# A change to a kernel

A Trainium2 kernel in raw Bass. Each change is traced through the code before it is run; then its result is given, and at the end why.

## The inputs

From the reference program:

~~~python
kernel_name = 'mk_adaln_d1_jaxref_r8_888ff4'
~~~

The reference program's inputs, by name, type and shape:

~~~text
L0_attn_x: float32 [1, 2048, 256]
L0_attn_rms_w: float32 [256]
L0_attn_wq: float32 [256, 256]
L0_attn_wk: float32 [256, 64]
L0_attn_wv: float32 [256, 64]
L0_attn_wo: float32 [256, 256]
L0_ffn_gate_weight: float32 [16, 256]
L0_ffn_e_score_correction_bias: float32 [16]
L0_ffn_gate_w: float32 [16, 128, 256]
L0_ffn_up_w: float32 [16, 128, 256]
L0_ffn_down_w: float32 [16, 256, 128]
L0_ffn_sh_gate_w: float32 [256, 256]
L0_ffn_sh_up_w: float32 [256, 256]
L0_ffn_sh_down_w: float32 [256, 256]
L0_c: float32 [1, 256]
L0_wmod: float32 [256, 1536]
~~~

## The kernel

This version passes the check below. Parts that the changes do not touch are left out, as marked.

~~~python
from contextlib import ExitStack
import concourse.bass as bass
from concourse import mybir
F32 = mybir.dt.float32
F32R = mybir.dt.float32r
BF16 = mybir.dt.bfloat16
ALU = mybir.AluOpType
ACT = mybir.ActivationFunctionType
AX = mybir.AxisListType
P = 128
S = 2048
D = 256
KD = D // P
NH, NKV, HD = 16, 4, 16
WINDOW = 64
NQK = NH + NKV
QKV = (NH + 2 * NKV) * HD
NT = S // P
KEYS = P + WINDOW
BLK = 64
NPAIR = NH // 2
SLOT = 64
NE, TOPK, NGRP, TOPG, EPG = 16, 4, 4, 2, 4
ROUTED_SCALE = 2.5
F = 128
NF = NE + 2
CH = 512
# ... lines 28 to 30 left out
WCOLS = NF * GU + NF * D
WCH = WCOLS // NT
DOWN0 = NF * GU
NEG = -3.0e38
SCALE = HD ** -0.5
LN_EPS, RMS_EPS = 1e-5, 1e-6
C_ID, C_COS, C_SIN, C_TRI, C_NHALF = 0, P, P + NT * HD, P + 2 * NT * HD, P + 2 * NT * HD + 16
NCF = C_NHALF + 1
# ... lines 39 to 46 stand in the diff
    def __add__(self, k):
        return Tile(self.m, self.d + k)
    def times(self, per, extra=0):
        return self.m * (2 * per) + (per * self.d + extra)
    def half(self, per, extra=0):
        return self.m * per + (per * (self.d // 2) + extra)
    def static(self):
        return isinstance(self.m, int)
    def index(self):
        return self.times(1)
def bc(ap, at, n):
    dims = [list(x) for x in ap.ap]
    dims.insert(at, [0, n])
    return bass.AP(ap.tensor, ap.offset, dims)
def build(nc, x, wqkv, wo, rms_w, gate_weight, bias, wbig, c, wmod, cf, cb, out):
    x1_dram = nc.dram_tensor("x1_scratch", (S, D), F32, kind="Internal").ap()
    with ExitStack() as ctx:
        def sb(name, shape, dt=F32):
            return ctx.enter_context(nc.sbuf_tensor(name, shape, dt))
        def sem(name):
            return ctx.enter_context(nc.semaphore(name))
        banks = [ctx.enter_context(nc.psum_tensor(f"bank{i}", [P, 512], F32)) for i in range(8)]
# ... lines 69 to 71 left out
        wqkv_s = sb("wqkv_s", [P, KD, QKV])
        wo_s = sb("wo_s", [P, KD, D])
# ... lines 74 to 77 left out
        cb_s = sb("cb_s", [P, NCB], BF16)
        mod_rows = sb("mod_rows", [P, 2, D])
        mod_cols = sb("mod_cols", [P, 6])
        silu_c = sb("silu_c", [P, 4, KD])
        c_wide = sb("c_wide", [P, KD, P])
        h2_hi = sb("h2_hi", [P, KD, S], F32R)
        h2_lo = sb("h2_lo", [P, KD, S], F32R)
        xs = sb("xs", [P, 4, D])
        x1_o = sb("x1_o", [P, 2, D])
        scratch = sb("scratch", [P, 3072])
        qt = sb("qt", [P, 2, NPAIR, P], F32R)
        kt = sb("kt", [P, 2, NKV, KEYS], F32R)
        qs = sb("qs", [P, NH, SLOT])
        ks = sb("ks", [P, 2 * NKV, SLOT])
        xv = sb("xv", [P, 2 * KD * KEYS + 4 * NKV * (HD + 1)])
        xnt = xv[:, 0:2 * KD * KEYS].rearrange("p (s k t) -> p s k t", s=2, k=KD)
        vv = xv[:, 2 * KD * KEYS:].rearrange("p (s w g d) -> p s w g d", s=2, w=2, g=NKV)
        rt = sb("rt", [P, 7, D])
        logits = sb("logits", [P, NT, NE])
        wt = xv[:, 0:S // 2].bitcast(BF16)
        stat = sb("stat", [P, 2, 6])
        mv = sb("mv", [P, 2, 2])
        tiny = sb("tiny", [P, 8])
        mx = sb("mx", [P, 2, NPAIR])
        ms = sb("ms", [P, 2, 2, NPAIR])
        cb_stage = rt[:, 0:3, :].rearrange("p a b -> p (a b)")[:, 0:NCB]
        rden = sb("rden", [P, NH])
        gtmp = w_stage[:, 0:NT * 28]
        ident = cf_s[:, C_ID:C_ID + P]
        identb = cb_s[:, B_ID:B_ID + P]
        pt = [scratch[:, 512 * i:512 * i + 512] for i in range(2)]
        rope_a = scratch[:, 1024:1344]
        rope_b = scratch[:, 1344:1664]
        rope_o = scratch[:, 1664:1984]
        mt = sb("mt", [4 * NPAIR, P], F32R)
        z, h, xn, attn, attnt, z2, h32 = (rt[:, i, :] for i in range(7))
        xa = [xs[:, 0, :], xs[:, 1, :]]
        xb = [xs[:, 2, :], xs[:, 3, :]]
        ve, rstd, ssq, msq, rrms, ve2, rstd2 = (tiny[:, i:i + 1] for i in range(7))
        nhalf = cf_s[:, C_NHALF:C_NHALF + 1]
# ... lines 118 to 125 left out
        s_xa = [sem("xa_loaded0"), sem("xa_loaded1")]
        s_xb = [sem("xb_loaded0"), sem("xb_loaded1")]
        s_st = sem("ln1_stats")
        s_ag = sem("ln1_aggregated")
        s_ve = sem("ln1_variance")
# ... lines 131 to 137 left out
        s_xn = sem("xn_ready")
        s_xtr = sem("xn_transposed")
        s_xnt = sem("xnt_ready")
        s_proj = sem("projected")
        s_v = sem("v_ready")
        s_ra = sem("rope_products")
        s_ro = sem("rope_done")
        s_qkhi = sem("qk_high")
        s_qklo = sem("qk_low")
        s_qktr = sem("qk_transposed")
        s_qkt = sem("qkt_ready")
        s_sc = sem("scores_for_max")
        s_mxr = sem("max_read")
        s_ms = sem("max_parts")
        s_mtr = sem("max_transposed")
        s_mt = sem("max_rows_ready")
        s_md = sem("max_rows_placed")
        s_ts = sem("scores_transposed")
        s_ex = sem("probs_ready")
        s_pv = sem("weighted_values")
        s_rd = sem("denominator_inverted")
        s_at = sem("attn_ready")
        s_atr = sem("attn_transposed")
        s_att = sem("attnt_ready")
        s_wo = sem("attn_projected")
        s_x1 = sem("x1_ready")
        s_x1s = [sem("x1_stored0"), sem("x1_stored1")]
        s_st2 = sem("ln2_stats")
        s_ag2 = sem("ln2_aggregated")
        s_ve2 = sem("ln2_variance")
        s_rstd2 = sem("ln2_rstd")
        s_z2 = sem("z2_ready")
        s_z2tr = sem("z2_transposed")
        s_h32 = sem("h2_ready")
        s_h2hi = sem("h2_high")
        s_h2lo = sem("h2_low")
        s_lg = sem("logits_product")
        s_lgr = sem("logits_read")
# ... lines 176 to 198 left out
        BK_G, BK_U, BK_Y, BK_WB, BK_YT = 0, 2, 4, 6, 6
# ... lines 200 to 209 left out
        ks2 = bass.AP(ks[:].tensor, ks[:].offset, [list(ks[:].ap[0]), [2 * SLOT, NKV], [2 * HD, 4], [1, HD]]).bitcast(F32R)
# ... lines 211 to 222 left out
        def live(j, lag):
            return j is None or 0 <= j - lag < NT
        def after(j, lag, back=1):
            return j is None or j - lag - back >= 0
        def ring(u):
            return banks[BK_RING + u % 4]
        @block.sync
        def _(sp):
            sp.dma_start(cf_s[:], cf).then_inc(s_const, 16)
            sp.dma_start(cb_stage, cb).then_inc(s_const, 16)
            sp.dma_start(silu_c[:, 0, :], c).then_inc(s_const, 16)
            sp.dma_start(xa[0], x[0:P, :]).then_inc(s_xa[0], 16)
            for k in range(KD):
                sp.dma_start(wmod_s[:, k, :], wmod[P * k:P * (k + 1), :]).then_inc(s_wmod, 16)
            sp.dma_start(wqkv_s[:], wqkv.rearrange("(k p) n -> p k n", p=P)).then_inc(s_small, 16)
            sp.dma_start(wo_s[:], wo.rearrange("(k p) n -> p k n", p=P)).then_inc(s_small, 16)
            sp.dma_start(gw_s[:], gate_weight.rearrange("(k p) n -> p k n", p=P)).then_inc(s_small, 16)
            sp.dma_start(rms_s[:], rms_w).then_inc(s_small, 16)
            sp.dma_start(bias_s[:], bc(bias.rearrange("(o n) -> o n", o=1)[0, :], 0, P)).then_inc(s_small, 16)
            def body(t, j):
                if live(j, 0) and j != 0:
# ... lines 244 to 249 stand in the diff
                    sp.dma_start(w_stage[:], wbig[bass.ds(t.index(), 1), :, :].rearrange("o p n -> (o p) n")).then_inc(s_wl, 16)
                n = t + (-2)
                if live(j, 2):
                    if after(j, 2, 2):
                        sp.wait_ge(s_x1, n.times(1, -1))
                    sp.dma_start(xb[n.par], x[bass.ds(n.times(P), P), :]).then_inc(s_xb[n.par], 16)
                    sp.wait_ge(s_mt, n.times(1, 1))
                    for hf in range(2):
                        for part in range(2):
# ... lines 259 to 268 stand in the diff
            for pr in range(2):
                sp.sem_inc(s_out[pr], 16)
            with sp.Fori(0, NC) as ci:
                sp.wait_ge(s_fin, ci * 2 + 2)
                sp.dma_start(xs[:], x1_dram[bass.ds(ci * CH, CH), :].rearrange("(t p) d -> p t d", p=P)).then_inc(s_x1l, 16)
                for pr in range(2):
                    sp.wait_ge(s_fin, ci * 2 + (pr + 3))
                    sp.dma_start(out[bass.ds(ci * CH + 2 * P * pr, 2 * P), :].rearrange("(t p) d -> p t d", p=P),
                                 ytok(pr)).then_inc(s_out[pr], 16)
            for pr in range(2):
                sp.wait_ge(s_out[pr], 16 * NC + 16)
        @block.gpsimd
        def _(pool):
            g = nc.gpsimd
            pool.wait_ge(s_const, 48)
            def body(t, j):
# ... lines 285 to 291 stand in the diff
                        pool.wait_ge(s_su, SETUP_STEPS)
                    if after(j, 0):
                        pool.wait_ge(s_xn, t.times(1))
# ... lines 295 to 303 stand in the diff
                    o = rope_o.rearrange("p (n d) -> p n d", d=HD)
                    if after(j, 1):
                        pool.wait_ge(s_qktr, n.times(3))
                    g.tensor_tensor(qs[:, :, 2 * HD:3 * HD].bitcast(F32R), o[:, 0:NH, :], qs[:, :, 0:HD], ALU.subtract).then_inc(s_qklo, 1)
                    g.tensor_tensor(k4[:, :, :, HD:2 * HD].bitcast(F32R), bc(o[:, NH:NQK, :], 2, 2), k4[:, :, :, 0:HD], ALU.subtract).then_inc(s_qklo, 1)
                if live(j, 0):
                    pool.wait_ge(s_msq, t.times(1, 1))
                    g.tensor_tensor(rrms, msq, nhalf, ALU.pow).then_inc(s_rrms, 1)
                    pool.wait_ge(s_whi, t.times(1, 1))
                    pool.wait_ge(s_const, 48)
                    at = t.times(WCH)
                    g.tensor_tensor(w_lo[:, bass.ds(at, WCH)], w_stage[:], w_hi[:, bass.ds(at, WCH)].bitcast(F32), ALU.subtract).then_inc(s_wlo, 1)
            turns(pool, body)
        @block.vector
        def _(dve):
# ... lines 319 to 343 left out
            def gate(g, mag, sgn, to):
# ... lines 345 to 347 left out
                chain(v.tensor_scalar(sgn, g, 0.0, 2.0, ALU.is_ge, ALU.mult))
                return v.scalar_tensor_tensor(to, sgn, -1.0, mag, ALU.add, ALU.mult)
            chain(gate(banks[5][:, 0:D], attn, attnt, z2))
            chain(gate(mod_cols[:, 4:6], tiny[:, 0:2], tiny[:, 2:4], mod_cols[:, 4:6]))
            dve.wait_ge(s_small, 80)
            chain(v.tensor_tensor(wo_s[:], wo_s[:], bc(z2, 1, KD), ALU.mult))
            for k in range(KD):
# ... lines 355 to 435 stand in the diff
                    src = banks[BK_PROJ][:, 0:NQK * HD].rearrange("p (n d) -> p n d", d=HD)
                    sw = bass.AP(src.tensor, src.offset + 1, [list(src.ap[0]), [HD, NQK], [2, HD // 2], [-1, 2]])
                    cos = bc(cf_s[:, bass.ds(n.times(HD, C_COS), HD)], 1, NQK)
# ... lines 439 to 467 stand in the diff
            ex, sc, ch, mk, rep, wgt, tmp = (rt[:, i, :] for i in range(7))
            step[0] = 0
            def link(ins):
                chain(ins, s_r)
            dve.wait_ge(s_rexp, 1)
            dve.wait_ge(s_wlo, NT)
            link(v.tensor_scalar(tmp, ex, 1.0, None, ALU.add))
            link(v.reciprocal(sc, tmp))
            link(v.tensor_tensor(E3(ch), E3(sc), bc(bias_s[:], 1, NT), ALU.add))
            c4 = G4(ch)
            prs = gtmp[:, 0:NT * 24].rearrange("p (t g s) -> p t g s", g=NGRP, s=6)
            v.tensor_tensor(prs[:, :, :, 0:3], c4[:, :, :, 0:3], c4[:, :, :, 1:4], ALU.add)
            v.tensor_tensor(prs[:, :, :, 3:5], c4[:, :, :, 0:2], c4[:, :, :, 2:4], ALU.add)
            link(v.tensor_tensor(prs[:, :, :, 5:6], c4[:, :, :, 0:1], c4[:, :, :, 3:4], ALU.add))
            gs = gtmp[:, NT * 24:NT * 28].rearrange("p (t g) -> p t g", g=NGRP)
            link(v.tensor_reduce(gs, prs, AX.X, ALU.max))
# ... lines 484 to 513 left out
            parts = w_parts
# ... lines 515 to 545 left out
            with dve.Fori(0, NC) as ci:
# ... lines 547 to 551 left out
                for pr in range(2):
# ... lines 553 to 556 left out
                    v.tensor_tensor(ytok(pr), banks[BK_YT + pr][:].rearrange("p (t d) -> p t d", t=2),
                                    xs[:, 2 * pr:2 * pr + 2, :], ALU.add).then_inc(s_fin, 1)
        @block.scalar
        def _(act):
            a = nc.scalar
            act.wait_ge(s_const, 48)
            a.activation(silu_c[:, 1, :], silu_c[:, 0, :], ACT.Exp, scale=-1.0).then_inc(s_su_act, 1)
# ... lines 564 to 585 stand in the diff
                    if after(j, 1, 2):
                        act.wait_ge(s_proj, n.times(1, -1))
                    a.activation(xnt[:, n.par, :, WINDOW:KEYS], banks[BK_T][:, 0:D].rearrange("p (k t) -> p k t", k=KD),
# ... lines 589 to 605 stand in the diff
                n = t + (-2)
                if live(j, 2):
                    act.wait_ge(s_mtr, n.times(1, 1))
                    if after(j, 2):
                        act.wait_ge(s_md, n.times(64))
                    a.activation(mt[:], banks[BK_S][0:4 * NPAIR, 0:P], ACT.Copy).then_inc(s_mt, 1)
                n = t + (-1)
                if live(j, 1):
                    act.wait_ge(s_ra, n.times(2, 2))
                    if j == 1:
                        act.wait_ge(s_ones, 9)
                    if after(j, 1, 2):
                        act.wait_ge(s_pv, n.times(4, -4))
# ... lines 619 to 637 stand in the diff
            act.sem_inc(s_sl, 2)
            act.sem_inc(s_yt, 2)
            with act.Fori(0, NC) as ci:
                for i in range(NF + 1):
                    nn = ci * NF + i
                    if i >= 1:
                        act.wait_ge(s_a, nn + 2)
                        act.wait_ge(s_afree, nn)
                        a.activation(a_hi[(i - 1) % 2], aa[(i - 1) % 2], ACT.Copy).then_inc(s_ahi, 1)
                    if i < NF:
                        act.wait_ge(s_g, nn + 1)
                        act.wait_ge(s_a, nn + 1)
                        a.activation(sl[i % 2], banks[BK_G + i % 2][:], ACT.Silu).then_inc(s_sl, 1)
                for k in range(KD):
                    act.wait_ge(s_afree, ci * NF + (NF + 2))
                    a.activation(yt[:, k, :], banks[BK_Y + k][:], ACT.Copy, scale=mod_cols[:, 4 + k:5 + k]).then_inc(s_yt, 1)
        @block.tensor
        def _(pe):
            mm = nc.tensor.matmul
            tr = nc.tensor.transpose
            pe.wait_ge(s_su, 4)
            pe.wait_ge(s_wmod, 16 * KD)
            for bank, lo_, n_ in ((4, 0, 2 * D), (5, 2 * D, D)):
                for k in range(KD):
                    mm(banks[bank][:, 0:n_], c_wide[:, k, :], wmod_s[:, k, lo_:lo_ + n_], start=(k == 0), stop=(k == KD - 1))
            for i in range(6):
                for k in range(KD):
                    last = mm(banks[6][:, i:i + 1], wmod_s[:, k, 3 * D + P * i:3 * D + P * (i + 1)], silu_c[:, 1, k:k + 1],
                              start=(k == 0), stop=(k == KD - 1))
            last.then_inc(s_modp, 1)
# ... lines 668 to 712 stand in the diff
            def values(n, i):
                b2, hf = i // 2, i % 2
                pe.wait_ge(s_ex, n.times(4, i + 1))
                if i == 0:
                    pe.wait_ge(s_v, n.times(1, 1))
                for p_ in range(NPAIR):
                    h_ = 2 * p_ + hf
# ... lines 720 to 728 stand in the diff
                        src = qs[:, 2 * p_:2 * p_ + 2, :].rearrange("p a b -> p (a b)")
                    else:
                        src = ks[:, 2 * a_:2 * a_ + 2, :].rearrange("p a b -> p (a b)")
# ... lines 732 to 821 stand in the diff
            def three(bank, whi, wlo, rhi, rlo, start, stop):
                mm(bank, whi, rhi, start=start, stop=False)
                mm(bank, whi, rlo, start=False, stop=False)
                return mm(bank, wlo, rhi, start=False, stop=stop)
            pe.sem_inc(s_afree, 2)
            pe.wait_ge(s_h2lo, NT)
            pe.wait_ge(s_wlo, NT)
            pe.wait_ge(s_lgr, NT)
            pe.wait_ge(s_x1, NT)
            pe.wait_ge(s_v, NT)
            def spread(ci, i):
                pe.wait_ge(s_wsl, ci * NE + (i - 1))
# ... lines 834 to 837 left out
            def gate_up(ci, i):
                nn = ci * NF + i
                for which, bank, sf, sd in ((0, BK_G, s_sl, s_g), (1, BK_U, s_a, s_u)):
                    pe.wait_ge(sf, nn + 1)
                    for k in range(KD):
                        whi, wlo = wmat(i * GU + (2 * k + which) * F, F)
                        last = three(banks[bank + i % 2][:], whi, wlo, h2_hi[:, k, bass.ds(ci * CH, CH)],
                                     h2_lo[:, k, bass.ds(ci * CH, CH)], k == 0, k == KD - 1)
                    last.then_inc(sd, 1)
            def down(ci, i):
                nn = ci * NF + i
                pe.wait_ge(s_alo, nn + 1)
                for k in range(KD):
                    whi, wlo = wmat(DOWN0 + i * D + P * k, P)
                    last = three(banks[BK_Y + k][:], whi, wlo, a_hi[i % 2], a_lo[i % 2], i == 0, i == NF - 1)
# ... lines 853 to 864 left out
            def finish(ci):
                for pr in range(2):
# ... lines 867 to 869 left out
                    for tt in range(2):
                        for k in range(KD):
                            c0 = (2 * pr + tt) * P
                            last = tr(banks[BK_YT + pr][:, D * tt + P * k:D * tt + P * (k + 1)], yt[:, k, c0:c0 + P], ident)
# ... lines 874 to 945 left out
~~~

## The check

Each version is built for the chip and then run in the instruction-level simulator with its race detector on. The run must end, and the outputs must be finite and agree with the reference within bounds. A version can fail by a data race, a semaphore race, a deadlock, NaN or inf, wrong values, a read of memory that it has not written, or a refusal by the build. The simulator fills memory that was never written with NaN and refuses most reads of bytes that still belong to an earlier tile.

## Change 1, to the kernel above

~~~diff
--- before.py
+++ after.py
@@ -39,8 +39,10 @@
 B_ID, B_MQ, B_MQ0, B_MT, B_MT0, B_SEL = 0, P, P + KEYS, P + 2 * KEYS, P + 2 * KEYS + BLK, P + 2 * KEYS + 2 * BLK
 NCB = B_SEL + NE
 BK_T, BK_PROJ, BK_S, BK_PV, BK_RING = 0, 1, 2, 3, 4
-T_USE = [8, 9, 11, 13]
-TR_USE = [10, 12, 14]
+USES = "Q0 Q1 K2 T0 T1 M0 M1 T2 M2 M3 T3 M4 M5 M6 M7".split()
+TR_USE = [USES.index(u) for u in ("Q0", "Q1", "K2")]
+MAX_USE = [USES.index(f"M{i}") for i in range(NPAIR)]
+T_USE = [USES.index(f"T{i}") for i in range(4)]
 class Tile:
     def __init__(self, m, d):
         self.m, self.d, self.par = m, d, d % 2
@@ -244,6 +246,10 @@
                     if after(j, 0, 2):
                         sp.wait_ge(s_z, t.times(1, -1))
                     sp.dma_start(xa[t.par], x[bass.ds(t.times(P), P), :]).then_inc(s_xa[t.par], 16)
+                n = t + (-4)
+                if live(j, 4):
+                    sp.wait_ge(s_x1, n.times(1, 1))
+                    sp.dma_start(x1_dram[bass.ds(n.times(P), P), :], x1_o[:, n.par, :]).then_inc(s_x1s[n.par], 16)
                 if live(j, 0):
                     if after(j, 0):
                         sp.wait_ge(s_wlo, t.times(1))
@@ -259,10 +265,6 @@
                             r = (2 * hf + part) * NPAIR
                             row = 64 * hf + 3 * HD + part
                             sp.dma_start(qt[row:row + 1, n.par, :, :].bitcast(F32), mt[r:r + NPAIR, :].bitcast(F32)).then_inc(s_md, 16)
-                n = t + (-3)
-                if live(j, 3):
-                    sp.wait_ge(s_x1, n.times(1, 1))
-                    sp.dma_start(x1_dram[bass.ds(n.times(P), P), :], x1_o[:, n.par, :]).then_inc(s_x1s[n.par], 16)
             turns(sp, body)
             for par in range(2):
                 sp.wait_ge(s_x1s[par], 16 * NT // 2)
@@ -285,7 +287,10 @@
                 if live(j, 0):
                     pool.wait_ge(s_ve, t.times(1, 1))
                     g.tensor_tensor(rstd, ve, nhalf, ALU.pow).then_inc(s_rstd, 1)
-                n = t + (-3)
+                n = t + (-4)
+                if live(j, 4):
+                    pool.wait_ge(s_ve2, n.times(1, 1))
+                    g.tensor_tensor(rstd2, ve2, nhalf, ALU.pow).then_inc(s_rstd2, 1)
                 if live(j, 0):
                     pool.wait_ge(s_z, t.times(1, 1))
                     if j == 0:
@@ -295,9 +300,6 @@
                     g.tensor_tensor(h, z, mod_rows[:, 1, :], ALU.mult).then_inc(s_hm, 1)
                     pool.wait_ge(s_hm, t.times(1, 1))
                     g.tensor_tensor(h, h, mod_rows[:, 0, :], ALU.add).then_inc(s_h, 1)
-                if live(j, 3):
-                    pool.wait_ge(s_ve2, n.times(1, 1))
-                    g.tensor_tensor(rstd2, ve2, nhalf, ALU.pow).then_inc(s_rstd2, 1)
                 n = t + (-1)
                 if live(j, 1):
                     pool.wait_ge(s_qkhi, n.times(2, 2))
@@ -355,81 +357,57 @@
                 ins = v.tensor_scalar(wqkv_s[:, k, :], wqkv_s[:, k, :], rms_s[:, k:k + 1], None, ALU.mult)
                 ins.then_inc(s_ones, 1)
             assert step[0] == SETUP_STEPS, step[0]
-            def norm1(t, j):
-                dve.wait_ge(s_xa[t.par], t.half(16, 16))
-                v.bn_stats(stat[:, 0, :], xa[t.par]).then_inc(s_st, 1)
-                dve.wait_ge(s_st, t.times(1, 1))
-                v.tensor_copy(tiny[:, 7:8], stat[:, 0, 0:1])
-                v.bn_aggr(mv[:, 0, :], stat[:, 0, :]).then_inc(s_ag, 1)
-                dve.wait_ge(s_ag, t.times(1, 1))
-                v.tensor_scalar(ve, mv[:, 0, 1:2], LN_EPS, None, ALU.add).then_inc(s_ve, 1)
-            def maxima(t, uses):
-                for u in uses:
-                    a, hf = u // 2, u % 2
-                    dve.wait_ge(s_sc, t.times(8, u + 1))
+            def maxima(t, parts):
+                for q in parts:
+                    a, hf = q // 2, q % 2
+                    dve.wait_ge(s_sc, t.times(8, q + 1))
                     v.tensor_reduce(mx[:, hf, 2 * a:2 * a + 2],
-                                    ring(u)[:, 0:2 * KEYS].rearrange("p (h k) -> p h k", h=2),
+                                    ring(MAX_USE[q])[:, 0:2 * KEYS].rearrange("p (h k) -> p h k", h=2),
                                     AX.X, ALU.max).then_inc(s_mxr, 1)
             def body(t, j):
-                n = t + (-3)
-                if live(j, 3):
-                    pv = banks[BK_PV][:, 0:NH * (HD + 1)].rearrange("p (h d) -> p h d", h=NH)
-                    dve.wait_ge(s_pv, n.times(4, 4))
-                    v.reciprocal(rden[:], pv[:, :, HD]).then_inc(s_rd, 1)
-                    dve.wait_ge(s_rd, n.times(1, 1))
-                    if after(j, 3):
-                        dve.wait_ge(s_atr, n.times(1))
-                    v.tensor_tensor(attn.rearrange("p (h d) -> p h d", h=NH), pv[:, :, 0:HD],
-                                    bc(rden[:], 2, HD), ALU.mult).then_inc(s_at, 1)
                 n = t + (-4)
                 if live(j, 4):
-                    dve.wait_ge(s_z2tr, n.times(1, 1))
-                    if after(j, 4):
-                        dve.wait_ge(s_lg, n.times(1))
-                    for k in range(KD):
-                        v.tensor_scalar(h32[:, P * k:P * (k + 1)], banks[BK_T][:, P * k:P * (k + 1)],
-                                        mod_cols[:, 2 + k:3 + k], mod_cols[:, k:k + 1],
-                                        ALU.mult, ALU.add).then_inc(s_h32, 1)
-                    dve.wait_ge(s_h32, n.times(2, 2))
-                    h3 = h32.rearrange("p (k t) -> p k t", k=KD)
-                    at = bass.ds(n.times(P), P)
-                    v.tensor_scalar(h2_hi[:, :, at], h3, 1.0, None, ALU.mult).then_inc(s_h2hi, 1)
-                    dve.wait_ge(s_h2hi, n.times(1, 1))
-                    v.tensor_tensor(h2_lo[:, :, at], h3, h2_hi[:, :, at].bitcast(F32), ALU.subtract).then_inc(s_h2lo, 1)
-                if live(j, 0):
-                    norm1(t, j)
-                n = t + (-2)
+                    dve.wait_ge(s_wo, n.times(1, 1))
+                    dve.wait_ge(s_xb[n.par], n.half(16, 16))
+                    if after(j, 4, 2):
+                        dve.wait_ge(s_x1s[n.par], n.half(16))
+                    v.tensor_tensor(x1_o[:, n.par, :], banks[BK_PV][:, 0:D], xb[n.par], ALU.add).then_inc(s_x1, 1)
+                    dve.wait_ge(s_x1, n.times(1, 1))
+                    v.bn_stats(stat[:, 1, :], x1_o[:, n.par, :]).then_inc(s_st2, 1)
+                if live(j, 0):
+                    dve.wait_ge(s_xa[t.par], t.half(16, 16))
+                    v.bn_stats(stat[:, 0, :], xa[t.par]).then_inc(s_st, 1)
+                if live(j, 4):
+                    dve.wait_ge(s_st2, n.times(1, 1))
+                    v.tensor_copy(tiny[:, 7:8], stat[:, 1, 0:1])
+                    v.bn_aggr(mv[:, 1, :], stat[:, 1, :]).then_inc(s_ag2, 1)
+                if live(j, 0):
+                    dve.wait_ge(s_st, t.times(1, 1))
+                    v.tensor_copy(tiny[:, 7:8], stat[:, 0, 0:1])
+                    v.bn_aggr(mv[:, 0, :], stat[:, 0, :]).then_inc(s_ag, 1)
+                if live(j, 4):
+                    dve.wait_ge(s_ag2, n.times(1, 1))
+                    v.tensor_scalar(ve2, mv[:, 1, 1:2], LN_EPS, None, ALU.add).then_inc(s_ve2, 1)
+                if live(j, 0):
+                    dve.wait_ge(s_ag, t.times(1, 1))
+                    v.tensor_scalar(ve, mv[:, 0, 1:2], LN_EPS, None, ALU.add).then_inc(s_ve, 1)
+                c_ = t + (-2)
                 if live(j, 2):
                     if after(j, 2):
-                        dve.wait_ge(s_ms, n.times(2))
-                    maxima(n, range(4))
+                        dve.wait_ge(s_ms, c_.times(2))
+                    maxima(c_, range(2))
                 if live(j, 0):
                     dve.wait_ge(s_rstd, t.times(1, 1))
                     if after(j, 0):
                         dve.wait_ge(s_h, t.times(1))
                     v.tensor_scalar(z, xa[t.par], mv[:, 0, 0:1], rstd, ALU.subtract, ALU.mult).then_inc(s_z, 1)
-                if live(j, 2):
-                    maxima(n, range(4, 8))
-                    dve.wait_ge(s_mxr, n.times(8, 8))
-                    if after(j, 2):
-                        dve.wait_ge(s_mtr, n.times(1))
-                    v.tensor_copy(ms[:, :, 0, :].bitcast(F32R), mx[:]).then_inc(s_ms, 1)
-                    dve.wait_ge(s_ms, n.times(2, 1))
-                    v.tensor_tensor(ms[:, :, 1, :].bitcast(F32R), mx[:], ms[:, :, 0, :], ALU.subtract).then_inc(s_ms, 1)
-                n = t + (-3)
-                if live(j, 3):
-                    dve.wait_ge(s_wo, n.times(1, 1))
-                    dve.wait_ge(s_xb[n.par], n.half(16, 16))
-                    if after(j, 3, 2):
-                        dve.wait_ge(s_x1s[n.par], n.half(16))
-                    v.tensor_tensor(x1_o[:, n.par, :], banks[BK_PV][:, 0:D], xb[n.par], ALU.add).then_inc(s_x1, 1)
-                    dve.wait_ge(s_x1, n.times(1, 1))
-                    v.bn_stats(stat[:, 1, :], x1_o[:, n.par, :]).then_inc(s_st2, 1)
-                    dve.wait_ge(s_st2, n.times(1, 1))
-                    v.tensor_copy(tiny[:, 7:8], stat[:, 1, 0:1])
-                    v.bn_aggr(mv[:, 1, :], stat[:, 1, :]).then_inc(s_ag2, 1)
-                    dve.wait_ge(s_ag2, n.times(1, 1))
-                    v.tensor_scalar(ve2, mv[:, 1, 1:2], LN_EPS, None, ALU.add).then_inc(s_ve2, 1)
+                if live(j, 4):
+                    dve.wait_ge(s_rstd2, n.times(1, 1))
+                    if after(j, 4):
+                        dve.wait_ge(s_z2tr, n.times(1))
+                    v.tensor_scalar(z2, x1_o[:, n.par, :], mv[:, 1, 0:1], rstd2, ALU.subtract, ALU.mult).then_inc(s_z2, 1)
+                if live(j, 2):
+                    maxima(c_, range(2, 4))
                 n = t + (-1)
                 if live(j, 1):
                     dve.wait_ge(s_proj, n.times(1, 1))
@@ -439,29 +417,61 @@
                     sin = bc(cf_s[:, bass.ds(n.times(HD, C_SIN), HD)].rearrange("p (i j) -> p i j", j=2), 1, NQK)
                     v.tensor_tensor(rope_a.rearrange("p (n d) -> p n d", d=HD), src, cos, ALU.mult).then_inc(s_ra, 1)
                     v.tensor_tensor(rope_b.rearrange("p (n i j) -> p n i j", i=HD // 2, j=2), sw, sin, ALU.mult).then_inc(s_ra, 1)
+                if live(j, 2):
+                    maxima(c_, range(4, 5))
+                if live(j, 1):
                     dve.wait_ge(s_ra, n.times(2, 2))
                     if after(j, 1):
                         dve.wait_ge(s_qklo, n.times(2))
                     v.tensor_tensor(rope_o, rope_a, rope_b, ALU.add).then_inc(s_ro, 1)
-                n = t + (-4)
-                if live(j, 4):
-                    dve.wait_ge(s_lg, n.times(1, 1))
-                    v.tensor_scalar(logits[:, bass.ds(n.index(), 1), :].rearrange("p o e -> p (o e)"),
-                                    banks[BK_S][:, 0:NE], 1.0, None, ALU.mult).then_inc(s_lgr, 1)
+                if live(j, 2):
+                    maxima(c_, range(5, 6))
                 if live(j, 0):
                     dve.wait_ge(s_ssq, t.times(1, 1))
                     v.tensor_scalar(msq, ssq, 1.0 / D, RMS_EPS, ALU.mult, ALU.add).then_inc(s_msq, 1)
-                n = t + (-3)
-                if live(j, 3):
-                    dve.wait_ge(s_rstd2, n.times(1, 1))
-                    if after(j, 3):
-                        dve.wait_ge(s_z2tr, n.times(1))
-                    v.tensor_scalar(z2, x1_o[:, n.par, :], mv[:, 1, 0:1], rstd2, ALU.subtract, ALU.mult).then_inc(s_z2, 1)
+                n = t + (-4)
+                if live(j, 4):
+                    dve.wait_ge(s_z2tr, n.times(1, 1))
+                    if after(j, 4):
+                        dve.wait_ge(s_lg, n.times(1))
+                    for k in range(KD):
+                        v.tensor_scalar(h32[:, P * k:P * (k + 1)], banks[BK_T][:, P * k:P * (k + 1)],
+                                        mod_cols[:, 2 + k:3 + k], mod_cols[:, k:k + 1],
+                                        ALU.mult, ALU.add).then_inc(s_h32, 1)
+                if live(j, 2):
+                    maxima(c_, range(6, 8))
+                    dve.wait_ge(s_mxr, c_.times(8, 8))
+                    if after(j, 2):
+                        dve.wait_ge(s_mtr, c_.times(1))
+                    v.tensor_copy(ms[:, :, 0, :].bitcast(F32R), mx[:]).then_inc(s_ms, 1)
+                    dve.wait_ge(s_ms, c_.times(2, 1))
+                    v.tensor_tensor(ms[:, :, 1, :].bitcast(F32R), mx[:], ms[:, :, 0, :], ALU.subtract).then_inc(s_ms, 1)
                 if live(j, 0):
                     dve.wait_ge(s_rrms, t.times(1, 1))
                     if after(j, 0):
                         dve.wait_ge(s_xtr, t.times(1))
                     v.tensor_scalar(xn, h, rrms, None, ALU.mult).then_inc(s_xn, 1)
+                h3 = h32.rearrange("p (k t) -> p k t", k=KD)
+                at = bass.ds(n.times(P), P)
+                if live(j, 4):
+                    dve.wait_ge(s_h32, n.times(2, 2))
+                    v.tensor_scalar(h2_hi[:, :, at], h3, 1.0, None, ALU.mult).then_inc(s_h2hi, 1)
+                d_ = t + (-3)
+                if live(j, 3):
+                    pv = banks[BK_PV][:, 0:NH * (HD + 1)].rearrange("p (h d) -> p h d", h=NH)
+                    dve.wait_ge(s_pv, d_.times(4, 4))
+                    v.reciprocal(rden[:], pv[:, :, HD]).then_inc(s_rd, 1)
+                    dve.wait_ge(s_rd, d_.times(1, 1))
+                    if after(j, 3):
+                        dve.wait_ge(s_atr, d_.times(1))
+                    v.tensor_tensor(attn.rearrange("p (h d) -> p h d", h=NH), pv[:, :, 0:HD],
+                                    bc(rden[:], 2, HD), ALU.mult).then_inc(s_at, 1)
+                if live(j, 4):
+                    dve.wait_ge(s_lg, n.times(1, 1))
+                    v.tensor_scalar(logits[:, bass.ds(n.index(), 1), :].rearrange("p o e -> p (o e)"),
+                                    banks[BK_S][:, 0:NE], 1.0, None, ALU.mult).then_inc(s_lgr, 1)
+                    dve.wait_ge(s_h2hi, n.times(1, 1))
+                    v.tensor_tensor(h2_lo[:, :, at], h3, h2_hi[:, :, at].bitcast(F32), ALU.subtract).then_inc(s_h2lo, 1)
             turns(dve, body)
             E3 = lambda a: a.rearrange("p (t e) -> p t e", e=NE)
             G4 = lambda a: a.rearrange("p (t g e) -> p t g e", g=NGRP, e=EPG)
@@ -564,22 +574,26 @@
             def exps(n, j, i):
                 u = T_USE[i]
                 act.wait_ge(s_ts, n.times(4, i + 1))
-                if i >= 2 or after(j, 2):
+                if i >= 2 or after(j, 3):
                     act.wait_ge(s_pv, n.times(4, i - 1))
                 a.activation(pt[i % 2], ring(u)[:], ACT.Exp, scale=SCALE).then_inc(s_ex, 1)
             def evac(n, j, i):
                 act.wait_ge(s_qktr, n.times(3, i + 1))
                 b = ring(TR_USE[i])[:].rearrange("p (a t) -> p a t", t=P)
-                if i == 0 and after(j, 1, 2):
+                if i == 0 and after(j, 2, 2):
                     act.wait_ge(s_ts, n.times(4, -4))
                 if i < 2:
                     a.activation(qt[:, n.par, 4 * i:4 * i + 4, :], b, ACT.Copy).then_inc(s_qkt, 1)
                 else:
-                    if after(j, 1):
+                    if after(j, 2):
                         act.wait_ge(s_qkt, n.times(4))
                         a.activation(kt[:, n.par, :, 0:WINDOW], kt[:, 1 - n.par, :, P:KEYS].bitcast(F32), ACT.Copy).then_inc(s_qkt, 1)
-                    a.activation(kt[:, n.par, :, WINDOW:KEYS], b, ACT.Copy).then_inc(s_qkt, 1 if after(j, 1) else 2)
+                    a.activation(kt[:, n.par, :, WINDOW:KEYS], b, ACT.Copy).then_inc(s_qkt, 1 if after(j, 2) else 2)
             def body(t, j):
+                n = t + (-2)
+                if live(j, 2):
+                    for i in range(3):
+                        evac(n, j, i)
                 n = t + (-1)
                 if live(j, 1):
                     act.wait_ge(s_xtr, n.times(1, 1))
@@ -589,17 +603,26 @@
                                  ACT.Copy).then_inc(s_xnt, 1 if after(j, 1) else 2)
                     if after(j, 1):
                         a.activation(xnt[:, n.par, :, 0:WINDOW], xnt[:, 1 - n.par, :, P:KEYS], ACT.Copy).then_inc(s_xnt, 1)
-                n = t + (-3)
+                m = t + (-3)
                 if live(j, 3):
-                    act.wait_ge(s_atr, n.times(1, 1))
-                    if after(j, 3):
-                        act.wait_ge(s_wo, n.times(1))
-                    a.activation(attnt, banks[BK_S][:, 0:D], ACT.Copy).then_inc(s_att, 1)
+                    for i in range(3):
+                        exps(m, j, i)
                 if live(j, 0):
                     act.wait_ge(s_h, t.times(1, 1))
                     if after(j, 0):
                         act.wait_ge(s_msq, t.times(1))
                     a.activation(sq_junk, h, ACT.Square, accum_out=ssq).then_inc(s_ssq, 1)
+                if live(j, 3):
+                    exps(m, j, 3)
+                if live(j, 1):
+                    act.wait_ge(s_ro, n.times(1, 1))
+                    if after(j, 1):
+                        act.wait_ge(s_qktr, n.times(3))
+                    o = rope_o.rearrange("p (n d) -> p n d", d=HD)
+                    a.activation(qs[:, :, 0:2 * HD].rearrange("p h (r d) -> p h r d", r=2).bitcast(F32R),
+                                 bc(o[:, 0:NH, :], 2, 2), ACT.Copy).then_inc(s_qkhi, 1)
+                    a.activation(ks2, bc(o[:, NH:NQK, :], 2, 4), ACT.Copy).then_inc(s_qkhi, 1)
+                if live(j, 0):
                     act.wait_ge(s_wl, t.times(16, 16))
                     act.wait_ge(s_const, 48)
                     a.activation(w_hi[:, bass.ds(t.times(WCH), WCH)], w_stage[:], ACT.Copy).then_inc(s_whi, 1)
@@ -619,19 +642,11 @@
                     a.activation(vv[:, n.par, :, :, 0:HD],
                                  banks[BK_PROJ][:, NQK * HD:NQK * HD + 2 * NKV * HD].rearrange("p (w g d) -> p w g d", w=2, g=NKV),
                                  ACT.Copy).then_inc(s_v, 1)
-                    act.wait_ge(s_ro, n.times(1, 1))
-                    if after(j, 1):
-                        act.wait_ge(s_qktr, n.times(3))
-                    o = rope_o.rearrange("p (n d) -> p n d", d=HD)
-                    a.activation(qs[:, :, 0:2 * HD].rearrange("p h (r d) -> p h r d", r=2).bitcast(F32R),
-                                 bc(o[:, 0:NH, :], 2, 2), ACT.Copy).then_inc(s_qkhi, 1)
-                    a.activation(ks2, bc(o[:, NH:NQK, :], 2, 4), ACT.Copy).then_inc(s_qkhi, 1)
-                m = t + (-2)
-                for i in range(4):
-                    if live(j, 2):
-                        exps(m, j, i)
-                    if live(j, 1) and i >= 1:
-                        evac(n, j, i - 1)
+                if live(j, 3):
+                    act.wait_ge(s_atr, m.times(1, 1))
+                    if after(j, 3):
+                        act.wait_ge(s_wo, m.times(1))
+                    a.activation(attnt, banks[BK_T][:, 0:D], ACT.Copy).then_inc(s_att, 1)
             turns(act, body)
             act.wait_ge(s_lgr, NT)
             a.activation(rt[:, 0, :], logits[:].rearrange("p t e -> p (t e)"), ACT.Exp, scale=-1.0).then_inc(s_rexp, 1)
@@ -668,45 +683,43 @@
             pe.wait_ge(s_ones, 9)
             pe.wait_ge(s_const, 48)
             pe.wait_ge(s_su, SETUP_STEPS)
-            def free(n_max, n_t, n_q, j, u):
-                v_ = u - 4 if u >= 4 else (u + 12 if u < 3 else 11)
+            def free(t, j, use):
+                u = USES.index(use)
                 same = u >= 4
-                if v_ < 8:
-                    if live(j, 2):
-                        pe.wait_ge(s_mxr, n_max.times(8, v_ + 1))
-                    return
-                if v_ in T_USE:
-                    i = T_USE.index(v_)
-                    if same and live(j, 2):
-                        pe.wait_ge(s_ex, n_t.times(4, i + 1))
-                    elif not same and (j is None or j - 3 >= 0):
-                        pe.wait_ge(s_ex, n_t.times(4, i - 3))
-                    return
-                i = TR_USE.index(v_)
-                if same and live(j, 1):
-                    pe.wait_ge(s_qkt, n_q.times(4, min(i + 1, 4)))
-                elif not same and (j is None or j - 2 >= 0):
-                    pe.wait_ge(s_qkt, n_q.times(4, (i + 1 if i < 2 else 4) - 4))
-            def maxpass(n, j, uses, first):
-                for u in uses:
-                    a_, hf = u // 2, u % 2
-                    free(n, n, n + 1, j, u)
-                    mq = B_MQ0 if first else B_MQ
-                    mm(ring(u)[:, 0:2 * KEYS], identb, bc(cb_s[:, mq:mq + KEYS], 1, 2), start=True, stop=True)
+                last = USES[u - 4] if same else USES[u + 12 if u < 3 else 11]
+                i = int(last[1])
+                if last[0] == "M" and live(j if same or j is None else j - 1, 2):
+                    c_ = t + (-2 if same else -3)
+                    pe.wait_ge(s_mxr, c_.times(8, i + 1))
+                elif last[0] == "T" and live(j, 3):
+                    pe.wait_ge(s_ex, (t + (-3)).times(4, i + 1))
+                elif last[0] in "QK" and live(j, 2):
+                    pe.wait_ge(s_qkt, (t + (-2)).times(4, i + 1 if i < 2 else 4))
+            def maxpass(t, j, parts):
+                n = t + (-2)
+                for q in parts:
+                    a_, hf, b = q // 2, q % 2, ring(MAX_USE[q])
+                    free(t, j, f"M{q}")
+                    mq = B_MQ0 if j == 2 else B_MQ
+                    mm(b[:, 0:2 * KEYS], identb, bc(cb_s[:, mq:mq + KEYS], 1, 2), start=True, stop=True)
+                    if q == 0:
+                        pe.wait_ge(s_qkt, n.times(4, 4))
                     for i in range(2):
                         p_ = 2 * a_ + i
-                        last = mm(ring(u)[:, i * KEYS:(i + 1) * KEYS], qt[64 * hf:64 * hf + 3 * HD, n.par, p_, :],
+                        last = mm(b[:, i * KEYS:(i + 1) * KEYS], qt[64 * hf:64 * hf + 3 * HD, n.par, p_, :],
                                   kt[64 * hf:64 * hf + 3 * HD, n.par, p_ // 2, :], start=False, stop=True, skip_group_check=True)
                     last.then_inc(s_sc, 1)
-            def tpass(n, j, i, first):
-                b2, hf = i // 2, i % 2
-                u = T_USE[i]
-                free(n, n, n + 1, j, u)
-                mq = B_MT0 if first and b2 == 0 else B_MT
-                mm(ring(u)[:], identb, bc(cb_s[:, mq:mq + BLK], 1, NPAIR), start=True, stop=True)
+            def tpass(t, j, i):
+                n = t + (-3)
+                b2, hf, b = i // 2, i % 2, ring(T_USE[i])
+                free(t, j, f"T{i}")
+                mq = B_MT0 if j == 3 and b2 == 0 else B_MT
+                mm(b[:], identb, bc(cb_s[:, mq:mq + BLK], 1, NPAIR), start=True, stop=True)
+                if i == 0:
+                    pe.wait_ge(s_md, n.times(64, 64))
                 R = 3 * HD + 2
                 for g_ in range(NKV):
-                    last = mm(ring(u)[:, P * g_:P * (g_ + 1)], kt[64 * hf:64 * hf + R, n.par, g_, BLK * b2:BLK * b2 + P],
+                    last = mm(b[:, P * g_:P * (g_ + 1)], kt[64 * hf:64 * hf + R, n.par, g_, BLK * b2:BLK * b2 + P],
                               qt[64 * hf:64 * hf + R, n.par, 2 * g_:2 * g_ + 2, BLK * b2:BLK * (b2 + 1)],
                               start=False, stop=True, skip_group_check=True)
                 last.then_inc(s_ts, 1)
@@ -720,9 +733,9 @@
                     last = mm(banks[BK_PV][BLK * b2:BLK * (b2 + 1), h_ * (HD + 1):(h_ + 1) * (HD + 1)],
                               pt[i % 2][:, BLK * p_:BLK * (p_ + 1)], vv[:, n.par, 1 - b2, p_ // 2, :], start=True, stop=True)
                 last.then_inc(s_pv, 1)
-            def qktr(n, j, i):
+            def qktr(t, j, i):
                 u = TR_USE[i]
-                free(n + (-1), n + (-1), n, j, u)
+                free(t, j, USES[u])
                 for a_ in range(4):
                     if i < 2:
                         p_ = 4 * i + a_
@@ -732,90 +745,83 @@
                     last = tr(ring(u)[:, P * a_:P * (a_ + 1)], src, ident)
                 last.then_inc(s_qktr, 1)
             def body(t, j):
-                n = t + (-4)
-                if live(j, 4):
-                    pe.wait_ge(s_z2, n.times(1, 1))
-                    pe.wait_ge(s_xnt, (t + (-1)).times(2) if live(j, 1) else 2 * NT)
+                b_, c_, d_, f_ = t + (-1), t + (-2), t + (-3), t + (-4)
+                if live(j, 2):
+                    pe.wait_ge(s_qklo, c_.times(2, 2))
+                    for i in range(3):
+                        qktr(t, j, i)
+                if live(j, 4):
+                    pe.wait_ge(s_att, f_.times(1, 1))
+                    for k in range(KD):
+                        last = mm(banks[BK_PV][:, 0:D], attnt[:, P * k:P * (k + 1)], wo_s[:, k, :], start=(k == 0), stop=(k == KD - 1))
+                    last.then_inc(s_wo, 1)
+                if live(j, 1):
+                    pe.wait_ge(s_xn, b_.times(1, 1))
+                    if not live(j, 4) and after(j, 1):
+                        pe.wait_ge(s_xnt, b_.times(2))
+                    for k in range(KD):
+                        last = tr(banks[BK_T][:, P * k:P * (k + 1)], xn[:, P * k:P * (k + 1)], ident)
+                    last.then_inc(s_xtr, 1)
+                if live(j, 3):
+                    if j == NT + 2:
+                        pe.wait_ge(s_mxr, 8 * NT)
+                    tpass(t, j, 0)
+                    tpass(t, j, 1)
+                if live(j, 2):
+                    maxpass(t, j, range(0, 2))
+                if live(j, 3):
+                    if after(j, 3):
+                        pe.wait_ge(s_x1, d_.times(1))
+                    values(d_, 0)
+                    tpass(t, j, 2)
+                if live(j, 2):
+                    maxpass(t, j, range(2, 4))
+                if live(j, 3):
+                    values(d_, 1)
+                    tpass(t, j, 3)
+                if live(j, 1):
+                    pe.wait_ge(s_xnt, b_.times(2, 2))
+                    if after(j, 1):
+                        pe.wait_ge(s_v, b_.times(1))
+                        pe.wait_ge(s_ra, b_.times(2))
+                    for k in range(KD):
+                        mm(banks[BK_PROJ][:, 0:QKV], xnt[:, b_.par, k, WINDOW:KEYS], wqkv_s[:, k, :], start=(k == 0), stop=(k == KD - 1))
+                    for k in range(KD):
+                        last = mm(banks[BK_PROJ][:, QKV:QKV + NKV * HD], xnt[:, b_.par, k, 0:P], wqkv_s[:, k, NQK * HD:QKV],
+                                  start=(k == 0), stop=(k == KD - 1))
+                    last.then_inc(s_proj, 1)
+                if live(j, 2):
+                    maxpass(t, j, range(4, 6))
+                if live(j, 4):
+                    pe.wait_ge(s_z2, f_.times(1, 1))
                     for k in range(KD):
                         last = tr(banks[BK_T][:, P * k:P * (k + 1)], z2[:, P * k:P * (k + 1)], ident)
                     last.then_inc(s_z2tr, 1)
-                n = t + (-2)
-                if live(j, 2):
-                    pe.wait_ge(s_qkt, n.times(4, 4))
-                    maxpass(n, j, range(4), j == 2)
-                n = t + (-1)
-                if live(j, 1):
-                    pe.wait_ge(s_xn, n.times(1, 1))
+                if live(j, 3):
+                    values(d_, 2)
+                if live(j, 2):
+                    maxpass(t, j, range(6, 8))
+                if live(j, 3):
+                    values(d_, 3)
+                if live(j, 2):
+                    pe.wait_ge(s_ms, c_.times(2, 2))
+                    if after(j, 4):
+                        pe.wait_ge(s_lgr, f_.times(1))
+                    tr(banks[BK_S][0:4 * NPAIR, 0:P], ms[:].rearrange("p a b c -> p (a b c)"), ident).then_inc(s_mtr, 1)
+                if live(j, 3):
                     if live(j, 4):
-                        pe.wait_ge(s_h32, (t + (-4)).times(2, 2))
-                    elif after(j, 1):
-                        pe.wait_ge(s_xnt, n.times(2))
+                        pe.wait_ge(s_h32, f_.times(2, 2))
+                    pe.wait_ge(s_at, d_.times(1, 1))
                     for k in range(KD):
-                        last = tr(banks[BK_T][:, P * k:P * (k + 1)], xn[:, P * k:P * (k + 1)], ident)
-                    last.then_inc(s_xtr, 1)
-                n = t + (-2)
-                if live(j, 2):
-                    maxpass(n, j, range(4, 8), j == 2)
-                n = t + (-3)
-                if live(j, 3):
-                    pe.wait_ge(s_at, n.times(1, 1))
-                    if after(j, 3, 2):
-                        pe.wait_ge(s_lgr, n.times(1, -1))
-                    elif after(j, 3, 0):
-                        pe.wait_ge(s_mt, n.times(1, 1))
-                    for k in range(KD):
-                        last = tr(banks[BK_S][:, P * k:P * (k + 1)], attn[:, P * k:P * (k + 1)], ident)
+                        last = tr(banks[BK_T][:, P * k:P * (k + 1)], attn[:, P * k:P * (k + 1)], ident)
                     last.then_inc(s_atr, 1)
-                n = t + (-1)
-                if live(j, 1):
-                    pe.wait_ge(s_xnt, n.times(2, 2))
-                    if after(j, 1):
-                        pe.wait_ge(s_v, n.times(1))
-                        pe.wait_ge(s_ra, n.times(2))
-                    for k in range(KD):
-                        mm(banks[BK_PROJ][:, 0:QKV], xnt[:, n.par, k, WINDOW:KEYS], wqkv_s[:, k, :], start=(k == 0), stop=(k == KD - 1))
-                    for k in range(KD):
-                        last = mm(banks[BK_PROJ][:, QKV:QKV + NKV * HD], xnt[:, n.par, k, 0:P], wqkv_s[:, k, NQK * HD:QKV],
-                                  start=(k == 0), stop=(k == KD - 1))
-                    last.then_inc(s_proj, 1)
-                n = t + (-3)
-                if live(j, 3):
-                    pe.wait_ge(s_att, n.times(1, 1))
-                    for k in range(KD):
-                        last = mm(banks[BK_PV][:, 0:D], attnt[:, P * k:P * (k + 1)], wo_s[:, k, :], start=(k == 0), stop=(k == KD - 1))
-                    last.then_inc(s_wo, 1)
-                n = t + (-2)
-                if live(j, 2):
-                    pe.wait_ge(s_ms, n.times(2, 2))
-                    tr(banks[BK_S][0:4 * NPAIR, 0:P], ms[:].rearrange("p a b c -> p (a b c)"), ident).then_inc(s_mtr, 1)
-                n = t + (-4)
-                if live(j, 4):
-                    pe.wait_ge(s_h32, n.times(2, 2))
+                if live(j, 4):
                     if live(j, 2):
-                        pe.wait_ge(s_mt, (t + (-2)).times(1, 1))
-                    elif live(j, 3):
-                        pe.wait_ge(s_att, (t + (-3)).times(1, 1))
+                        pe.wait_ge(s_mt, c_.times(1, 1))
+                    pe.wait_ge(s_h32, f_.times(2, 2))
                     for k in range(KD):
                         last = mm(banks[BK_S][:, 0:NE], h32[:, P * k:P * (k + 1)], gw_s[:, k, :], start=(k == 0), stop=(k == KD - 1))
                     last.then_inc(s_lg, 1)
-                m, q = t + (-2), t + (-1)
-                if live(j, 2):
-                    pe.wait_ge(s_md, m.times(64, 64))
-                    tpass(m, j, 0, j == 2)
-                    tpass(m, j, 1, j == 2)
-                    if after(j, 2):
-                        pe.wait_ge(s_x1, m.times(1))
-                if live(j, 1):
-                    pe.wait_ge(s_qklo, q.times(2, 2))
-                for i in range(3):
-                    if live(j, 1):
-                        qktr(q, j, i)
-                    if live(j, 2):
-                        values(m, i)
-                        if i < 2:
-                            tpass(m, j, i + 2, False)
-                if live(j, 2):
-                    values(m, 3)
             turns(pe, body)
             def wmat(at, n_):
                 return w_hi[:, at:at + n_], w_lo[:, at:at + n_]
~~~

### Trace

1. Hunks in order.
- Constants: ring order becomes the 15-name list USES, with MAX_USE, T_USE and TR_USE derived from it (banks 4 to 7).
- SP: the x1_o store moves from lag 3 to 4 and ahead of the w_stage load.
- Pool: rstd2 moves to lag 4, before hm/h.
- DVE: x1, LN2 and z2 move to lag 4 and interleave with LN1; maxima are split; h32, h2_hi, attn, lgr and h2_lo are reordered.
- ACT: exps lag 3, evac lag 2, qkhi earlier, attnt reads BK_T.
- PE: `free` is rewritten, T and values take lag 3, qktr lag 2, wo lag 4, and atr writes BK_T.

2. Ring banks. By u % 4: bank 4 holds Q0, T1, M2, M5; bank 5 holds Q1, M0, M3, M6; bank 6 holds K2, M1, T3, M7; bank 7 holds T0, T2, M4. `last = USES[u - 4] if same else USES[u + 12 if u < 3 else 11]` gives Q0←M5, Q1←M6, K2←M7, T0←M4, each the bank's true last user. PE issues Q0 Q1 K2 T0 T1 M0 M1 T2 M2 M3 T3 M4 M5 M6 M7, the list's order. In a middle turn every wait names the right reader: M2 waits s_ex 4n+2, M7 waits s_ex 4n+4, T3 waits s_mxr 8n+2.

3. Ring edges. At j=2 no T runs, so M2, M4 and M7 get no wait from `free`. M2 follows Q0 on bank 4, but M0 already waited `s_qkt, n.times(4, 4)`. M4's bank 7 has no earlier user. M7 follows M1 on bank 6; M6 waited s_mxr 4, which exceeds M1's 2. At j=3, Q0 tests live(2,2), true, and waits s_mxr 6. At j=18 T1 and T3 follow M5 and M7 of turn 17 with no wait of their own, and `if j == NT + 2: pe.wait_ge(s_mxr, 8 * NT)` covers both. T2 waits T0's s_ex.

4. BK_T now serves xtr, z2tr and atr. xtr(t-1) follows atr(t-4) of the previous turn; `wait_ge(s_att, f_.times(1, 1))` before wo orders it after ACT's read. At j=2,3 the s_xnt wait stands in. z2tr follows proj, which waited s_xnt 2t. atr waits `s_h32, f_.times(2, 2)`; at j=3 there is no z2tr and proj's s_xnt covers it. At j=17 and later z2tr has no proj before it, but wo waited s_att. ACT's xnt read and DVE's h32 read each follow their own s_xtr and s_z2tr. Ordered.

5. BK_S: mtr, then lg. mtr at j≥5 waits s_lgr f (j=5: 1, which is lg 0). At j=4 no lg has run. lg waits s_mt for the same turn. At j=18 and 19 no mtr exists, so does lg(14) overwrite lg(13) before DVE read it? lg waits s_h32 30; those h32 operations sit after lgr(13) in DVE's FIFO, and in between DVE waited on its own s_x1 at the head of turn 18. The Trainium skill's VectorE page says the next op does not start until the pipe empties, so the read is done.

6. BK_PV: values(t-3) follows x1(t-4)'s read by `s_x1, d_.times(1)` (count t-3, tiles 0..t-4). wo follows attn's read through s_att←s_atr←s_at. Closed.

7. Two-deep buffers with the longer lag. evac(t-2) overwrites qt/kt of tile t-4; `s_ts, n.times(4, -4)` is 4(t-3), so all T of t-4 are done, from turn t-1. T(t-3) reads the other parity. vv of tile t-1 replaces t-3, whose values run in this very turn: the act wait `s_pv, n.times(4, -4)` is 4(t-2), including V3 of t-3. ACT meets it after exps 3, so no cycle. x1_o reuse: `s_x1s[n.par], n.half(16)`. xb load of t-2 waits s_x1 t-3, so tile t-4 is consumed. pt: exps 2 waits pv 4n+1, exps 3 waits 4n+2, and exps 0,1 wait on the previous tile's.

8. s_qkt count. First tile j=2: 1+1+2. Later: 1+1+1+1, since after(j,2) is true from j=3. `free` uses 4n+1, 4n+2, 4n+4. It agrees.

9. Deadlock, middle turn. PE: qktr needs s_qklo(t-2), done last turn. wo needs att(t-4), last turn. xtr needs xn(t-1). T0 needs md(t-3): SP issued it after mt(t-3), last turn. ACT evac, xnt, exps 0,1 follow these. V0 needs x1(t-4), DVE's first act. T2, M2 (ex 2), M3 (mxr 1), V1, T3 (mxr 2). Square needs h, from z, which DVE issues after maxima 0,1. exps 3 follows. proj needs xnt; DVE rope then M4 (ex 3), rope_o, M5 (mxr 3). msq needs ssq. z2tr needs z2, already issued. V2, M6, M7 (ex 4), ms, mtr. xn needs rrms, which Pool issues after qklo←qkhi←s_ro. ACT mt needs mtr, then v needs pv. attn needs V3. atr needs at. lg needs mt; lgr needs lg. No edge points backwards. SP's w load precedes its s_mt wait, so w_hi is not blocked.

10. qkhi now precedes ACT's `if j == 1: act.wait_ge(s_ones, 9)`. Can it race with setup fills of qs/ks? qkhi waits s_ro ← s_proj ← PE's `pe.wait_ge(s_ones, 9)` ahead of its loop. Covered.

11. Names and indices. In DVE, `n` is t-1 for both rope parts, then t-4 again before h32, and stays so for h2_hi, lgr, h2_lo; attn uses d_. `at = bass.ds(n.times(P), P)` is built for j<4 with a negative start but never indexed. In ACT, n is t-1 at qkhi, m is t-3 at attnt. The `turns` helper is left out; after(j,4,2) is new, but with a symbolic j=5 its wait is 16·(1//2)=0, harmless.

12. Same-engine hazards. Two `tensor_copy(tiny[:, 7:8], ...)` now have only bn_aggr and an s_st wait between them: a write after write on DVE with no wait on the first. Nothing printed reads that column. Also h2_lo(15) now comes after lgr, so s_rexp no longer implies its read of h32 finished before `tmp` (rt[6], the same bytes) is written. Both are program-order pairs on a strict FIFO; the VectorE page's warning concerns read-after-write. Each new read-after-write keeps its wait: s_st2, s_ag2, s_h2hi, s_ra, s_ms.

13. Tail. PE's waits on s_h2lo, s_lgr, s_x1, s_v at NT cover banks 0 to 3; the ring's last readers (mxr 8NT, ex before values) cover 4 to 7. SP waits all x1 stores before reloading xs. sq_junk's place is left out.

14. Weighing. No certain fault appears. The riskiest new access is atr into BK_T, closed by `pe.wait_ge(s_h32, f_.times(2, 2))` and by the s_att wait before wo. What remains is the chance that the two same-engine pairs of step 12 are reported as a race, or an unseen alias. The forecast is a pass.

Verdict before the run: it passes the check (chance of passing: 82 in 100).

### Result

The version failed with a data race.

~~~text
RaceCondition: Single-core race (core 0)
WRITE(tiny) without proper synchronization with prior op WRITE(tiny) which is DVE instruction #91, but this WRITE is only synchronized with DVE instructions through #90.
Prior Instruction I-587 : DVE TensorCopy wait:S[ln2_stats]>=R[DVE_tmp_568] out=[dt.float32@tiny_set+7:[[8, 128], [1, 1]]] in=[dt.float32@stat_set+6:[[12, 128], [1, 1]]] 
Current Instruction I-592 : DVE TensorCopy wait:S[ln1_stats]>=R[DVE_tmp_589] out=[dt.float32@tiny_set+7:[[8, 128], [1, 1]]] in=[dt.float32@stat_set:[[12, 128], [1, 1]]] 
~~~

## Trying a fix

Step 12 found it: I-587 (#91) and I-592 both write `tiny[:, 7:8]`; the `ln1_stats` wait reaches only #90. A separate, ordered column suffices: `ve2`, which DVE rewrites after `s_ag2`. Its second pair, `h32` against `tmp`, needs a wait on `s_h2lo`.

~~~diff
--- before.py
+++ after.py
@@ -380,5 +380,5 @@
                 if live(j, 4):
                     dve.wait_ge(s_st2, n.times(1, 1))
-                    v.tensor_copy(tiny[:, 7:8], stat[:, 1, 0:1])
+                    v.tensor_copy(ve2, stat[:, 1, 0:1])
                     v.bn_aggr(mv[:, 1, :], stat[:, 1, :]).then_inc(s_ag2, 1)
                 if live(j, 0):
@@ -481,4 +481,5 @@
                 chain(ins, s_r)
             dve.wait_ge(s_rexp, 1)
+            dve.wait_ge(s_h2lo, NT)
             dve.wait_ge(s_wlo, NT)
             link(v.tensor_scalar(tmp, ex, 1.0, None, ALU.add))
~~~

The two copies now write different columns. Pool's earlier read of `ve2` is closed by DVE's `s_rstd2` wait in the previous turn, and the real `ve2` write follows the `s_ag2` wait. No space or increment is added, and `s_h2lo` reaches NT before its new wait. The remaining risk is another unsynchronized pair, or an alias in left-out lines, hidden by the first race. Chance of passing: 84 in 100.

The patched version passed the check.

The run confirms that the check passes with both hunks; neither was tested alone, and the patched version was not run on a chip. The first hunk cures the write pair: no shared bytes remain, and the interleaving stays. The second makes DVE wait once more before `tmp`; whether the check requires that wait is not shown. Waiting on `s_ag2` before the LN1 copy would also order the writes (not run).

## Why change 1 failed

The deciding rule comes from the message: for this check, queue order on DVE alone does not order two writes to the same bytes; a waited semaphore that covers the first, or an explicit drain between them, must. The passing kernel wrote the same column twice, but `dve.wait_ge(s_ag, t.times(1, 1))` stood between the copies, and `s_ag2` was waited before the next turn.

On a chip no harm is expected (not run): no printed line reads column 7, so either order leaves the results alone.

The trace in hindsight. Step 12 closed the pair it had found as "program-order pairs on a strict FIFO". It assumed that the checker accepts issue order, and that the VectorE warning about read-after-write exempts other hazards. The passing kernel gave no support for that: the `s_ag` wait in the removed `norm1`, which guards the read of `mv`, also covered the first copy, so that pair never rested on issue order alone. Listing what each DVE wait proves would have ended at the `bn_stats` before the copy.

The second pair in step 12 is open in the same way, as a write after a read: `h2_lo` now follows `lgr`, so `s_rexp` does not cover its read of `h32` before `tmp` overwrites it. That it would be reported is likely, not run. The patched version adds `dve.wait_ge(s_h2lo, NT)` and does not have it.

Step 5 reached a sound conclusion from a weak reason: the VectorE page also says that a next op that is not held starts earlier. What orders that read is DVE's later wait on its own `s_x1`, which the step also names, ahead of the `s_h32` that PE awaits before `lg`.

To carry over. When a reordering interleaves two chains on one engine other than PE, check every byte both chains write, dummy outputs included: this checker wants a waited semaphore that covers the first write, or an explicit drain, and the wait that covered it may have moved behind the second.
